# A change to a kernel

A Trainium2 kernel in raw Bass. Each change is traced through the code before it is run; then its result is given, and at the end why.

## The inputs

From the reference program:

~~~python
kernel_name = 'mk_metaformer_d1_conv_nchw256_r2_66d7ad'
_drawn_inputs = setup_inputs
def setup_inputs(seed: int=0):
    np.random.seed(seed)
    _w = jnp.asarray
    def _rec_inputs():
        import jax
        import jax.numpy as jnp
        _gk = jax.random.key(seed)
        x = -0.000125 + 0.9999 * jax.random.normal(jax.random.fold_in(_gk, 1), (32, 128, 32, 32), jnp.float32)
        return x
    x = _rec_inputs()
    def _L0_conv_setup():
        import jax, jax.numpy as jnp
        from jax import lax
        import numpy as np
        K = 3
        PAD = 1
        STRIDE = 1
        key = jax.random.key(seed)
        ks = jax.random.split(key, 6)
        b, c, h, w = (32, 128, 32, 32)
        dim = 128
        x = jax.random.normal(ks[0], (b, c, h, w), dtype=jnp.float32)
        w1 = jax.random.normal(ks[1], (dim * K * K, dim), dtype=jnp.float32) * 0.02
        b1 = jax.random.normal(ks[2], (dim * K * K,), dtype=jnp.float32) * 0.02
        w2 = jax.random.normal(ks[3], (dim * K * K, dim), dtype=jnp.float32) * 0.02
        b2 = jax.random.normal(ks[4], (dim * K * K,), dtype=jnp.float32) * 0.02
        bias = jnp.zeros((dim,), dtype=jnp.float32)
        return {'x': x, 'w1': w1, 'b1': b1, 'w2': w2, 'b2': b2, 'bias': bias}
    _L0_conv_all = _L0_conv_setup()
    _L0_conv_in = {k: v for k, v in _L0_conv_all.items() if k in ('w1', 'b1', 'w2', 'b2', 'bias')}
    del _L0_conv_all
    def _L0_ffn_setup():
        import jax, jax.numpy as jnp
        import numpy as np
        TOP_K = 2
        key = jax.random.key(seed)
        ks = jax.random.split(key, 4)
        B, L, D, H, E = (8, 2048, 128, 512, 8)
        s = 0.02
        return {'x': jax.random.normal(ks[0], (B, L, D), jnp.float32), 'Wg': jax.random.normal(ks[1], (D, E), jnp.float32) * s, 'bg': jnp.zeros((E,), jnp.float32), 'W1': jax.random.normal(ks[2], (E, D, H), jnp.float32) * s, 'b1': jnp.zeros((E, H), jnp.float32), 'W2': jax.random.normal(ks[3], (E, H, D), jnp.float32) * s, 'b2': jnp.zeros((E, D), jnp.float32)}
    _L0_ffn_all = _L0_ffn_setup()
    _L0_ffn_in = {k: v for k, v in _L0_ffn_all.items() if k in ('Wg', 'bg', 'W1', 'b1', 'W2', 'b2')}
    del _L0_ffn_all
    return {'x': x, 'L0_conv_w1': _L0_conv_in['w1'], 'L0_conv_b1': _L0_conv_in['b1'], 'L0_conv_w2': _L0_conv_in['w2'], 'L0_conv_b2': _L0_conv_in['b2'], 'L0_conv_bias': _L0_conv_in['bias'], 'L0_ffn_Wg': _L0_ffn_in['Wg'], 'L0_ffn_bg': _L0_ffn_in['bg'], 'L0_ffn_W1': _L0_ffn_in['W1'], 'L0_ffn_b1': _L0_ffn_in['b1'], 'L0_ffn_W2': _L0_ffn_in['W2'], 'L0_ffn_b2': _L0_ffn_in['b2']}
def setup_inputs(seed=0):
    import zlib
    import numpy as np
    out = dict(_drawn_inputs(seed))
    spreads = {'L0_conv_bias': (0.0, 0.33),
     'L0_ffn_bg': (0.0, 0.741),
     'L0_ffn_b1': (0.0, 0.8),
     'L0_ffn_b2': (0.0, 0.467)}
    factors = {'L0_ffn_Wg': 3.31, 'L0_ffn_W1': 6.1, 'L0_ffn_W2': 5.562}
    for name, (base, spread) in spreads.items():
        noise = np.random.default_rng([zlib.crc32(name.encode()), seed]).standard_normal(out[name].shape)
        drawn = base * np.exp(spread * noise) if base else spread * noise
        out[name] = jnp.asarray(drawn.astype(out[name].dtype))
    for name, factor in factors.items():
        out[name] = (out[name] * factor).astype(out[name].dtype)
    return out
~~~

## The kernel

This version passes the check below. Parts that the changes do not touch are left out, as marked.

~~~python
from contextlib import ExitStack
import concourse.bass as bass
from concourse import mybir
ALU = mybir.AluOpType
ACT = mybir.ActivationFunctionType
AX_X = mybir.AxisListType.X
F32 = mybir.dt.float32
F16 = mybir.dt.float16
BF16 = mybir.dt.bfloat16
I32 = mybir.dt.int32
U32 = mybir.dt.uint32
P = 128
TAPS = 9
# ... lines 14 to 18 left out
WSCALE = 64.0
class Chain:
    def __init__(self, eng, sem, per_round):
        self.eng, self.sem, self.per_round, self.base, self.n = eng, sem, per_round, 0, 0
    def begin(self, n):
        self.base, self.n = n * self.per_round, 0
# ... lines 25 to 34 left out
def conv_moe_block(nc, x, conv_w1, conv_b1, conv_w2, conv_b2, conv_bias, Wg, bg, W1, b1, W2, b2, out):
    NIMG, C, HH, WW = x.shape
    PIX = HH * WW
    NBLK = PIX // P
    NTOK = NIMG * PIX
    E, D, H = W1.shape
    HS = H // P
# ... lines 42 to 44 left out
    NU, NB2 = NIMG // 2, 2 * NBLK
# ... lines 46 to 49 left out
    G = E + 1
    DVE_TAPS = [k for k in range(TAPS) if k not in PE_TAPS]
    NPAIR = E * (E - 1) // 2
# ... lines 53 to 60 stand in the diff
    NT_COLS = -(-NT // P)
    RW = D + 5
    W_LO, W_HI, ID, NMR, RSTD = range(D, D + 5)
# ... lines 64 to 71 stand in the diff
    x_v = x.rearrange("n c h w -> n c (h w)")
    out_v = out.rearrange("n c h w -> n c (h w)")
    row = lambda v, n: v.rearrange("(a n) -> a n", a=1)
    with ExitStack() as ctx:
        def sb(name, shape, dt=F32, held=ctx):
            return held.enter_context(nc.sbuf_tensor(name, shape, dt))
        def psum(name, cols):
            return ctx.enter_context(nc.psum_tensor(name, [P, cols], F32))
        def sem(name):
            return ctx.enter_context(nc.semaphore(name))
        ones = sb("ones", [P, P])
        mean_w = sb("mean_w", [P, P])
        centre_w = sb("centre_w", [P, P])
        ident = sb("ident", [P, P])
# ... lines 86 to 89 left out
        eps_t = sb("eps_t", [P, 1])
# ... lines 91 to 106 stand in the diff
        cw = sb("cw", [P, 2, TAPS * P])
# ... lines 108 to 114 left out
        psA = psum("psA", 1024)
        psV = psum("psV", 1024)
        psT = psum("psT", 1024)
        psG = psum("psG", 512)
        psR = psum("psR", 512)
        R_CNT, R_TAP = NB2 * NPAIR, (NB2 + 1) * NPAIR
        assert R_TAP + 4 * TAPS <= 512 and NB2 * G <= 512
        psVar, psConv = psV[:, 0:HALF], psV[:, HALF:2 * HALF]
# ... lines 123 to 130 stand in the diff
        x_in = [sem(f"x_in{j}") for j in range(4)]
        xc_ready, sq_ready, var_ready, ln_ready, sd_ready = map(sem, ("xc_ready", "sq_ready", "var_ready", "ln_ready", "sd_ready"))
        l_ready, sum_ready = sem("l_ready"), sem("sum_ready")
        tap_ready, z_ready, ez_ready, taps_ready, diag_ready, conv_ready = map(
            sem, ("tap_ready", "z_ready", "ez_ready", "taps_ready", "diag_ready", "conv_ready"))
        cv_ready, x_used, x1_ready = map(sem, ("cv_ready", "x_used", "x1_ready"))
        tok_ready, stat_ready, ssq_ready, tln_ready, rstd_ready, kept = map(
            sem, ("tok_ready", "stat_ready", "ssq_ready", "tln_ready", "rstd_ready", "kept"))
        lg_ready, gap_ready, e2_ready, pairs_ready, rank_ready, idx_ready = map(
            sem, ("lg_ready", "gap_ready", "e2_ready", "pairs_ready", "rank_ready", "idx_ready"))
        rank_read, routed_ready = sem("rank_read"), sem("routed_ready")
        rows_out = [sem(f"rows_out{j}") for j in range(4)]
        ch_tap, ch_win, ch4, chb = map(sem, ("dve_tap_logits", "dve_window", "dve_s4", "dve_b"))
# ... lines 144 to 150 stand in the diff
        ye_in = [sem(f"ye_in{j}") for j in range(4)]
        yT_ready, o_ready = sem("yT_ready"), sem("o_ready")
        o_out = [sem(f"o_out{j}") for j in range(4)]
# ... lines 154 to 159 left out
        negm, rstd, nmr = ([sb(f"{n}{p}", [P, NB2]) for p in range(2)] for n in ("negm", "rstd", "nmr"))
# ... lines 161 to 165 left out
        base = sb("base", [P, NPAIR])
# ... lines 167 to 173 left out
        tab = sb("tab", [1, NT_COLS * P * TW], I32)
# ... lines 175 to 181 left out
        diag = [sb(f"diag{k}", [P, N_PE, P], held=phase_a) for k in range(2)]
# ... lines 183 to 197 stand in the diff
        img = lambda t: t[:, :].rearrange("p (h w) -> p h w", w=WW)
        spread = lambda t: t[:, :].unsqueeze(2).broadcast_to([P, NB2, E])
        per_blk = lambda t, n: t[:, :].unsqueeze(1).broadcast_to([P, NB2, n])
        FIRST, LAST = 6, NU - 2
        class Step:
# ... lines 203 to 213 left out
            def slot(self, stage):
                return (self.r - (stage - 1)) % 2
        def run_steps(eng, step):
            for s in range(FIRST):
                step(Step(s // 2, s % 2))
            with eng.Fori(FIRST // 2, LAST // 2, 1) as t:
                for r in range(2):
# ... lines 221 to 228 stand in the diff
            elif k < NPAIR:
                top = (k - NUP + 1) * CAP - 1
# ... lines 231 to 237 stand in the diff
            for free in o_out:
                sp.sem_inc(free, 16)
            def load(n, q):
                sp.dma_start(xb[q][:, :], x_v[n] if isinstance(n, int) else x_v[bass.ds(n, 1)].rearrange("a c m -> (a c) m")).then_inc(x_in[q], 16)
            load(0, 0)
            for dst, src in (
                (cw[:, 0, :], conv_w1.rearrange("(c k) j -> c (k j)", k=TAPS)),
                (cw[:, 1, :], conv_w2.rearrange("(c k) j -> c (k j)", k=TAPS)),
                (cb[:, 0, :], conv_b1.rearrange("(c k) -> c k", k=TAPS)),
# ... lines 247 to 264 stand in the diff
                    load(4 * t + j + 4, j)
            sp.wait_ge(tab_ready, 1)
            for k in range(NPAIR // 4):
                pad(sp, k)
# ... lines 269 to 272 left out
            sp.wait_ge(tab_out, 16)
            sp.dma_start(tab[:, :], tab_dram.rearrange("(a n) f -> a (n f)", a=1)).then_inc(tab_in, 16)
            sp.wait_ge(tab_in, 16)
            for j in range(4):
# ... lines 277 to 293 stand in the diff
            for j in range(4):
                load_e(0, j)
            with sp.Fori(1, NIMG // 4, 1) as t:
# ... lines 297 to 302 left out
        def _(pool):
            gp = nc.gpsimd
# ... lines 305 to 310 left out
            gp.memset(bias_sel[:, :], 0.0)
            gp.memset(zero28[:, :], 0.0)
            for j in range(4):
# ... lines 314 to 326 stand in the diff
                             pattern=[[1, P]], channel_multiplier=-1).then_inc(s_const, 1)
            routed = pool.alloc_register("routed")
            images = pool.alloc_register("images")
            tiles = pool.alloc_register("tiles")
            for reg in (routed, images, tiles):
                pool.reg_mov(reg, 0)
            with pool.Fori(0, NU // 2, 1) as t:
                for p in range(2):
                    pool.reg_alu(routed, routed, 1, ALU.add)
                    pool.reg_alu(images, images, 2, ALU.add)
                    pool.wait_ge(s_const, 3)
                    pool.wait_ge(routed_ready, routed)
                    pool.wait_ge(kept, images)
# ... lines 340 to 357 stand in the diff
            for n in range(5):
                act.wait_ge(s_setup_pe, n + 1)
                k = min(4, 2 * TAPS - 4 * n)
# ... lines 361 to 378 stand in the diff
                act.wait_ge(xc_ready, st_.count(1, 2, k + 1))
                if not st_.fixed or st_.t + st_.r + k > 0:
                    act.wait_ge(sum_ready, st_.count(1, 2, k))
                sc_.activation(sq[:, :], psA[:, :], ACT.Square).then_inc(sq_ready, 1)
# ... lines 383 to 422 left out
            def step(st_):
# ... lines 424 to 450 left out
                    square(st_.next(), 0)
# ... lines 452 to 511 stand in the diff
                    act.dma_start(out_v[bass.ds(4 * t + j, 1)].rearrange("a c m -> (a c) m"), oe[j][:, :]).then_inc(o_out[j], 16)
        @block.tensor
        def _(pe):
            te = nc.tensor
            pe.wait_ge(s_const, 3)
            pe.wait_ge(s_load, 16 * 8)
            for n in range(5):
                k = min(4, 2 * TAPS - 4 * n)
                if n >= 2:
                    pe.wait_ge(s_setup_act, n - 1)
                for m in range(k):
# ... lines 523 to 532 stand in the diff
                if h == 0:
                    pe.wait_ge(x_in[j], 16 * (st_.turns(1) + 1))
                    if not st_.fixed or st_.t + st_.r + k > 0:
                        pe.wait_ge(l_ready, st_.count(1, 2, k))
# ... lines 537 to 594 left out
            def step(st_):
# ... lines 596 to 619 left out
                for quarter in range(4):
# ... lines 621 to 624 left out
                        centre(st_.next(), 0, quarter - 2)
# ... lines 626 to 701 stand in the diff
                    pe.wait_ge(o_ready, 4 * t + j + 1)
                    for b in range(NBLK):
                        last = te.transpose((psA if j % 2 == 0 else psV)[:, b * P:(b + 1) * P], ye[j][:, b, :], ident[:, :])
                    last.then_inc(yT_ready, 1)
        @block.vector
        def _(dve):
            v = nc.vector
            dve.wait_ge(s_const, 3)
# ... lines 710 to 736 stand in the diff
            c4 = Chain(dve, ch4, 26)
            def norm(st_, k):
                j = 2 * st_.slot(1) + k
# ... lines 740 to 743 left out
            def tap_softmax(st_):
# ... lines 745 to 747 left out
                both = lambda t: t.unsqueeze(2).broadcast_to([P, TAPS, 2])
# ... lines 749 to 790 left out
            def choose(st_):
# ... lines 792 to 805 left out
                for a in range(E - 1):
                    n = E - 1 - a
                    last = v.scalar_tensor_tensor(out=pairs[:, :, OFF[a]:OFF[a] + n], in0=mh[:, :, a + 1:E], scalar=1.0 if a < UP_A else -1.0,
                                                  in1=mh[:, :, a:a + 1].broadcast_to([P, NB2, n]), op0=ALU.mult, op1=ALU.mult)
                last.then_inc(pairs_ready, 1)
            def weigh(st_):
                link = c4.link
                r_ = rows[st_.slot(4)]
# ... lines 814 to 818 left out
                link(v.tensor_tensor(dw[:, :], wa[:, :], wb[:, :], ALU.subtract))
                link(v.tensor_tensor(fd[:, :], flag[:, :], dw[:, :], ALU.mult))
# ... lines 821 to 827 stand in the diff
                c4.end()
# ... lines 829 to 841 left out
            def step(st_):
# ... lines 843 to 868 left out
                if st_.on(1):
# ... lines 870 to 877 stand in the diff
            dve.wait_ge(idx_ready, NU)
            v.tensor_copy(base_i[:, :], base[:, :]).then_inc(tab_ready, 1)
            link(v.tensor_tensor(cnt[:, :], base[:, :], pair_base[:, :], ALU.subtract))
# ... lines 881 to 908 left out
            for side, src in enumerate((ta, tb_)):
                link(v.tensor_scalar(t_off[:, :, side], src[:, :], float(EW), None, ALU.mult))
# ... lines 911 to 959 stand in the diff
                    dve.wait_ge(yT_ready, 4 * t + j + 1)
                    dve.wait_ge(o_out[j], 16 + 16 * t)
                    v.tensor_copy(oe[j][:, :], (psA if j % 2 == 0 else psV)[:, :]).then_inc(o_ready, 1)
# ... lines 963 to 983 left out
~~~

## The check

Each version is built for the chip and then run in the instruction-level simulator with its race detector on. The run must end, and the outputs must be finite and agree with the reference within bounds. A version can fail by a data race, a semaphore race, a deadlock, NaN or inf, wrong values, a read of memory that it has not written, or a refusal by the build. The simulator fills memory that was never written with NaN and refuses most reads of bytes that still belong to an earlier tile.

## Change 1, to the kernel above

~~~diff
--- before.py
+++ after.py
@@ -53,8 +53,7 @@
     UP_A = 2
     NUP = UP_A * (2 * E - UP_A - 1) // 2
     NREG = max(NUP, NPAIR - NUP)
-    T = 2 * P
-    TB = T // P
+    T = P
     CAP = NTOK + 2 * T
     OFF = [a * (2 * E - a - 1) // 2 for a in range(E - 1)]
     NT = NTOK // T + NPAIR
@@ -64,8 +63,10 @@
     TW, T_ROW, T_EXP, T_OFF = 8, 0, 1, 4
     O_1H, O_1L, O_2, O_B2 = 0, H, 2 * H, 4 * H
     EW = 4 * H + D
-    RING = 6
-    assert NT % RING == 0 and RING % 6 == 0
+    RING = 12
+    LOOPS = NT // RING - 1
+    AHEAD = 6
+    assert RING % 4 == 0 and LOOPS > 1
     rows_dram = nc.dram_tensor("rows_by_pair", [NREG * CAP + T, RW], F32).ap()
     y_dram = nc.dram_tensor("token_out", [NTOK, D], F32).ap()
     tab_dram = nc.dram_tensor("tile_table", [NT_COLS * P, TW], I32).ap()
@@ -91,16 +92,17 @@
         desc = sb("desc", [P, E])
         pair_base = sb("pair_base", [P, NPAIR])
         tile_no = sb("tile_no", [P, NT_COLS])
-        pad_rows = sb("pad_rows", [P, TB, RW])
+        pad_rows = sb("pad_rows", [P, RW])
         bias_sel = sb("bias_sel", [P, P], F16)
+        ident_h = sb("ident_h", [P, P], F16)
         stage = sb("stage", [P, E * H])
         wall = sb("wall", [P, E * EW], F16)
         wall_e = wall[:, :].rearrange("p (e w) -> p e w", w=EW)
         w2_e = wall_e[:, :, O_2:O_B2].rearrange("p e (s t d) -> p e s t d", s=HS, t=2)
         stage_1 = stage[:, :].rearrange("p (e h) -> p e h", e=E)
         stage_2 = stage[:, :].rearrange("p (e s d) -> p e s d", e=E, s=HS)
-        b1col = sb("b1col", [P, E * HS])
-        b1row = sb("b1row", [E * HS, P])
+        b1r = sb("b1r", [E, H])
+        b1n = sb("b1n", [E, H])
         b2st = sb("b2st", [P, E * D])
         b2_e = wall_e[:, :, O_B2:EW]
         b2low = sb("b2low", [P, E * D], F16)
@@ -123,8 +125,9 @@
         s_load = sem("weights_loaded")
         s_stage = sem("stage_loaded")
         s_const = sem("constants_made")
-        s_b2 = sem("b2_loaded")
+        s_b2, s_b1 = sem("b2_loaded"), sem("b1_negated")
         s_high, s_low = sem("weights_high"), sem("weights_low")
+        s_shift, s_shifted = sem("shift_products"), sem("weights_shifted")
         s_setup_pe = sem("setup_products")
         s_setup_act = sem("setup_act")
         s_setup_dve = sem("setup_dve")
@@ -144,7 +147,8 @@
         tab_ready, tab_out, tab_in, padded = map(sem, ("tab_ready", "tab_out", "tab_in", "padded"))
         row_in = [sem(f"row_in{r}") for r in range(RING)]
         y_out = [sem(f"y_out{r}") for r in range(RING)]
-        xn_done, ysum_done = sem("xn_done"), sem("ysum_done")
+        xn_done, row_seen = sem("xn_done"), sem("row_seen")
+        xt_done, turn_seen = sem("xt_done"), sem("turn_seen")
         xT_ready, xh_done, xl_done, h_ready, g_done, hi0_done, hi1_done, lo_done, y_ready, ya_done, yt_done = map(
             sem, ("xT_ready", "xh_done", "xl_done", "h_ready", "g_done", "hi0_done", "hi1_done", "lo_done", "y_ready",
                   "ya_done", "yt_done"))
@@ -183,15 +187,15 @@
         cv = [sb(f"cv{k}", [P, PIX], held=phase_a) for k in range(2)]
         rows = [sb(f"rows{p}", [P, NB2, RW], held=phase_a) for p in range(2)]
         phase_a.close()
-        rt = [sb(f"rt{r}", [P, TB, RW]) for r in range(RING)]
-        xn = [sb(f"xn{q}", [P, TB, D]) for q in range(2)]
-        xh = [sb(f"xh{q}", [P, T], F16) for q in range(2)]
-        xl = [sb(f"xl{q}", [P, T], F16) for q in range(2)]
-        g = [sb(f"g{q}", [P, HS * T]) for q in range(2)]
-        gh = [sb(f"gh{q}", [P, HS * T], F16) for q in range(2)]
-        gl = [sb(f"gl{q}", [P, HS * T], F16) for q in range(2)]
-        ya = [sb(f"ya{r}", [P, TB, 2 * D]) for r in range(RING)]
-        yt = [sb(f"yt{r}", [P, TB, D]) for r in range(RING)]
+        rt = [sb(f"rt{r}", [P, RW]) for r in range(RING)]
+        xn = [sb(f"xn{q}", [P, D]) for q in range(4)]
+        xs = [sb(f"xs{q}", [P, 2, D], F16) for q in range(4)]
+        xt = [sb(f"xt{q}", [P, 2, P], F16) for q in range(4)]
+        g = [[sb(f"g{side}{q}", [P, H]) for q in range(2)] for side in range(2)]
+        gh = [[sb(f"gh{side}{q}", [P, H], F16) for q in range(2)] for side in range(2)]
+        gl = [[sb(f"gl{side}{q}", [P, H], F16) for q in range(2)] for side in range(2)]
+        ya = [sb(f"ya{q}", [P, D]) for q in range(2)]
+        yt = [sb(f"yt{r}", [P, D]) for r in range(RING)]
         ye = [sb(f"ye{j}", [P, NBLK, D]) for j in range(4)]
         oe = [sb(f"oe{j}", [P, PIX]) for j in range(4)]
         inner = lambda j: lp[j][:, 1:1 + HH, 1:1 + WW]
@@ -221,8 +225,10 @@
                     step(Step(t, r))
             for s in range(LAST, NU + 3):
                 step(Step(s // 2, s % 2))
-        hbank = (psV, psT)
-        ybank = (psG, psR)
+        hbank = lambda side, r: (psA, psV)[side][:, H * (r % 2):H * (r % 2 + 1)]
+        xbank = lambda r: psT[:, 512 * (r % 2):512 * (r % 2) + P].bitcast(F16).rearrange("p (n t) -> p n t", n=2)
+        ybank = lambda side: (psG, psR)[side][:, 0:D]
+        shift_bank = [bank[:, half:half + H] for bank in (psA, psV, psT) for half in (0, 512)] + [psG[:, :], psR[:, :]]
         def pad(eng, k):
             if k < NUP:
                 first = eng.value_load(base_i[0:1, k:k + 1], min_val=k * CAP, max_val=k * CAP + NTOK)
@@ -231,7 +237,7 @@
                 first = eng.value_load(base_i[0:1, k:k + 1], min_val=top - NTOK, max_val=top) - (T - 1)
             else:
                 first = NREG * CAP
-            eng.dma_start(rows_dram[bass.ds(first, T), :].rearrange("(p b) f -> p b f", b=TB), pad_rows[:, :, :]).then_inc(padded, 16)
+            eng.dma_start(rows_dram[bass.ds(first, T), :], pad_rows[:, :]).then_inc(padded, 16)
         block = ctx.enter_context(nc.Block())
         @block.sync
         def _(sp):
@@ -247,18 +253,18 @@
                 (cb[:, 1, :], conv_b2.rearrange("(c k) -> c k", k=TAPS)),
                 (conv_b[:, :], conv_bias.rearrange("(c a) -> c a", a=1)),
                 (wg[:, :], Wg), (bgrow[:, :], row(bg, E)),
-                (b1row[:, :], b1.rearrange("e (s p) -> (e s) p", p=P)),
+                (b1r[:, :], b1),
             ):
                 sp.dma_start(dst, src).then_inc(s_load, 16)
             for j in range(1, 4):
                 load(j, j)
-            sp.dma_start(stage_1, W1.rearrange("e d h -> d e h")).then_inc(s_stage, 16)
+            sp.dma_start(stage_2, W2.rearrange("e (s p) d -> p e s d", p=P)).then_inc(s_stage, 16)
             sp.wait_ge(s_const, 1)
             b2_flat = b2.rearrange("(a e) d -> a (e d)", a=1)
             sp.dma_start(b2st[0:1, :], b2_flat).then_inc(s_b2, 16)
             sp.dma_start(b2st[32:33, :], b2_flat).then_inc(s_b2, 16)
             sp.wait_ge(s_low, 1)
-            sp.dma_start(stage_2, W2.rearrange("e (s p) d -> p e s d", p=P)).then_inc(s_stage, 16)
+            sp.dma_start(stage_1, W1.rearrange("e d h -> d e h")).then_inc(s_stage, 16)
             with sp.Fori(0, NIMG // 4 - 1, 1) as t:
                 for j in range(4):
                     sp.wait_ge(x_used, 4 * t + j + 1)
@@ -277,17 +283,21 @@
                 sp.wait_ge(rows_out[j], 16 * NBLK * (NIMG // 4))
             sp.wait_ge(padded, 16 * (NPAIR + 1))
             def load_rows(first, r):
-                sp.dma_start(rt[r][:, :, :], rows_dram[bass.ds(first, T), :].rearrange("(p b) f -> p b f", b=TB)).then_inc(row_in[r], 16)
+                sp.dma_start(rt[r][:, :], rows_dram[bass.ds(first, T), :]).then_inc(row_in[r], 16)
             for r in range(RING):
                 first = sp.value_load(tab[0:1, TW * r:TW * r + 1], min_val=0, max_val=NREG * CAP)
                 load_rows(first, r)
-            with sp.Fori(1, NT // RING, 1) as t:
+            with sp.Fori(1, LOOPS + 1, 1) as t:
                 for r in range(RING):
                     first = sp.value_load(tab[0:1, bass.ds((RING * t + r) * TW, 1)], min_val=0, max_val=NREG * CAP)
-                    sp.wait_ge(y_out[r], 16 * TB * t)
+                    sp.wait_ge(y_out[r], 16 * t)
                     load_rows(first, r)
+            for j in range(RING * (LOOPS + 1), NT):
+                first = sp.value_load(tab[0:1, TW * j:TW * j + 1], min_val=0, max_val=NREG * CAP)
+                sp.wait_ge(y_out[j % RING], 16 * (j // RING))
+                load_rows(first, j % RING)
             for r in range(RING):
-                sp.wait_ge(y_out[r], 16 * TB * (NT // RING))
+                sp.wait_ge(y_out[r], 16 * len(range(r, NT, RING)))
             def load_e(t, j):
                 n = 4 * t + j
                 sp.dma_start(ye[j][:, :, :], y_dram.rearrange("(n b p) d -> n p b d", b=NBLK, p=P)[bass.ds(n, 1)].rearrange("a p b d -> (a p) b d")).then_inc(ye_in[j], 16)
@@ -314,13 +324,13 @@
                 gp.memset(lp[j][:, :, :], 0.0)
             for p in range(2):
                 gp.iota(rows[p][:, :, ID].bitcast(I32), [[P, NB2]], base=(2 * p - 4) * PIX, channel_multiplier=1)
-            gp.memset(pad_rows[:, :, :], 0.0)
+            gp.memset(pad_rows[:, :], 0.0)
             gp.iota(desc[:, :], [[-1, E]], base=E, channel_multiplier=0, allow_small_or_imprecise_dtypes=True)
             gp.iota(tile_no[:, :], [[P, NT_COLS]], base=0, channel_multiplier=1, allow_small_or_imprecise_dtypes=True)
             gp.iota(pair_base[:, :], [[1, NPAIR]], base=0, channel_multiplier=0,
                     allow_small_or_imprecise_dtypes=True).then_inc(s_const, 1)
             pool.wait_ge(s_const, 2)
-            gp.iota(pad_rows[:, :, ID].bitcast(I32), [[0, TB]], base=NTOK, channel_multiplier=1)
+            gp.iota(pad_rows[:, ID:ID + 1].bitcast(I32), [[0, 1]], base=NTOK, channel_multiplier=1)
             gp.affine_select(out=ident[:, :], in_=ones[:, :], compare_op=ALU.is_equal, fill=0.0, base=0,
                              pattern=[[-1, P]], channel_multiplier=1)
             gp.affine_select(out=tri[:, :], in_=ones[:, :], compare_op=ALU.is_gt, fill=0.0, base=0,
@@ -340,18 +350,37 @@
                     for b in range(NB2):
                         gp.indirect_dma_start(rows_dram, bass.IndirectOffsetOnAxis(ap=idx[p][:, b:b + 1].bitcast(U32), axis=0),
                                               rows[p][:, b, :], None).then_inc(rows_out[2 * p + b // NBLK], 16)
-            with pool.Fori(0, NT // RING, 1) as t:
+            def normalise(j, r, t):
+                q = r % 4
+                pool.wait_ge(row_in[r % RING], 16 * (t + r // RING + 1))
+                pool.sem_inc(row_seen, 1)
+                gp.tensor_scalar(xn[q][:, :], rt[r % RING][:, 0:D], rt[r % RING][:, RSTD:RSTD + 1], rt[r % RING][:, NMR:NMR + 1], ALU.mult, ALU.add).then_inc(xn_done, 1)
+                pool.wait_ge(xn_done, j + 1)
+                if not isinstance(j, int) or j >= 4:
+                    pool.wait_ge(xT_ready, j - 3)
+                pool.sem_inc(turn_seen, 1)
+                gp.tensor_copy(xs[q][:, 0, :], xn[q][:, :]).then_inc(xh_done, 1)
+                pool.wait_ge(xh_done, j + 1)
+                gp.tensor_tensor(xs[q][:, 1, :], xn[q][:, :], xs[q][:, 0, :], ALU.subtract).then_inc(xl_done, 1)
+            def scatter(j, r):
+                pool.reg_alu(tiles, tiles, 2, ALU.add)
+                pool.wait_ge(s_const, 3)
+                pool.wait_ge(ya_done, tiles)
+                gp.indirect_dma_start(y_dram, bass.IndirectOffsetOnAxis(ap=rt[r][:, ID:ID + 1].bitcast(U32), axis=0),
+                                      yt[r][:, :], None, bounds_check=NTOK - 1, oob_is_err=False).then_inc(y_out[r], 16)
+            for j in range(AHEAD):
+                normalise(j, j, 0)
+            for j in range(RING):
+                normalise(j + AHEAD, j + AHEAD, 0)
+                scatter(j, j)
+            with pool.Fori(1, LOOPS, 1) as t:
                 for r in range(RING):
-                    pool.wait_ge(ya_done, 2 * (RING * t + r) + 4)
-                    gp.tensor_tensor(yt[r][:, :, :], ya[r][:, :, 0:D], ya[r][:, :, D:2 * D], ALU.add).then_inc(ysum_done, 1)
-                    pool.wait_ge(ysum_done, RING * t + r + 1)
-                    gp.tensor_tensor(yt[r][:, :, :], yt[r][:, :, :], rt[r][:, :, 0:D], ALU.add).then_inc(yt_done, 1)
-                    pool.reg_alu(tiles, tiles, 1, ALU.add)
-                    pool.wait_ge(s_const, 3)
-                    pool.wait_ge(yt_done, tiles)
-                    for b in range(TB):
-                        gp.indirect_dma_start(y_dram, bass.IndirectOffsetOnAxis(ap=rt[r][:, b, ID:ID + 1].bitcast(U32), axis=0),
-                                              yt[r][:, b, :], None, bounds_check=NTOK - 1, oob_is_err=False).then_inc(y_out[r], 16)
+                    normalise(RING * t + r + AHEAD, r + AHEAD, t)
+                    scatter(RING * t + r, r)
+            for j in range(RING * LOOPS, NT):
+                if j + AHEAD < NT:
+                    normalise(j + AHEAD, (j + AHEAD) % RING, (j + AHEAD) // RING)
+                scatter(j, j % RING)
         @block.scalar
         def _(act):
             sc_ = nc.scalar
@@ -361,18 +390,14 @@
                 sc_.activation(cwT[:, :, :, :].rearrange("p a k c -> p (a k) c")[:, 4 * n:4 * n + k, :],
                                (psA if n % 2 == 0 else psV)[:, 0:k * P].rearrange("p (k c) -> p k c", c=P), ACT.Copy).then_inc(s_setup_act, 1)
             act.wait_ge(s_setup_pe, 6)
-            sc_.activation(b1col[:, :], psG[:, 0:E * HS], ACT.Copy).then_inc(s_setup_act, 1)
             sc_.activation(bgb[:, :], psG[:, 64:64 + E], ACT.Copy).then_inc(s_setup_act, 1)
-            def split_weights(n):
-                act.wait_ge(s_stage, 16 * (n + 1))
-                if n == 0:
-                    sc_.activation(wall_e[:, :, O_1H:O_1L], stage_1, ACT.Copy, scale=WSCALE).then_inc(s_high, 1)
-                    act.wait_ge(s_b2, 32)
-                    sc_.activation(b2_e, b2st[:, :].rearrange("p (e d) -> p e d", e=E), ACT.Copy, scale=WSCALE).then_inc(s_high, 1)
-                else:
-                    for e in range(E):
-                        last = sc_.activation(w2_e[:, e, :, 0, :], stage_2[:, e, :, :], ACT.Copy, scale=WSCALE)
-                    last.then_inc(s_high, 1)
+            def split_weights():
+                act.wait_ge(s_stage, 16)
+                for e in range(E):
+                    last = sc_.activation(w2_e[:, e, :, 0, :], stage_2[:, e, :, :], ACT.Copy, scale=WSCALE)
+                last.then_inc(s_high, 1)
+                act.wait_ge(s_b2, 32)
+                sc_.activation(b2_e, b2st[:, :].rearrange("p (e d) -> p e d", e=E), ACT.Copy, scale=WSCALE).then_inc(s_high, 1)
             act.wait_ge(s_const, 3)
             sc_.add_instruction(mybir.InstLoadActFuncSet(name=nc.get_next_instruction_name(), act_func_set_id=EXP_LN_TABLES, ins=[], outs=[]))
             def square(st_, k):
@@ -452,60 +477,50 @@
                 if st_.on(1):
                     act.wait_ge(z_ready, st_.count(1, 1, 1))
                     sc_.activation(ez[:, :, :], zd[:, :, :], ACT.Exp).then_inc(ez_ready, 1)
-                if st_.fixed and 2 * st_.t + st_.r < 2:
-                    split_weights(st_.r)
+                if st_.first:
+                    split_weights()
             run_steps(act, step)
             act.wait_ge(tab_ready, 1)
             for k in range(NPAIR // 2 + 1, NPAIR + 1):
                 pad(act, k)
-            act.wait_ge(tab_in, 16)
-            def normalise(j, r, t):
-                q = r % 2
-                act.wait_ge(row_in[r], 16 * (t + 1))
+            for e in range(E):
+                act.wait_ge(s_shifted, e + 1)
+                sc_.activation(wall_e[:, e, O_1H:O_1L], stage_1[:, e, :], ACT.Copy, scale=WSCALE).then_inc(s_high, 1)
+            def high(j, r):
+                act.wait_ge(xT_ready, j + 1)
+                if not isinstance(j, int) or j >= 4:
+                    act.wait_ge(h_ready, 2 * j - 6)
+                sc_.activation(xt[r % 4][:, :, :], xbank(r), ACT.Copy).then_inc(xt_done, 1)
+            def gelu(j, side, r):
+                act.wait_ge(h_ready, 2 * j + side + 1)
                 if not isinstance(j, int) or j >= 2:
-                    act.wait_ge(xT_ready, j - 1)
-                for b in range(TB):
-                    last = sc_.activation(xn[q][:, b, :], rt[r][:, b, 0:D], ACT.Identity, bias=rt[r][:, b, NMR:NMR + 1], scale=rt[r][:, b, RSTD:RSTD + 1])
-                last.then_inc(xn_done, 1)
-            def high(j, q):
-                act.wait_ge(xT_ready, j + 1)
-                sc_.activation(xh[q][:, :], psA[:, 512 * q:512 * q + T], ACT.Copy).then_inc(xh_done, 1)
-            def gelu(j, side):
-                at = TW * j + T_EXP + side
-                e = act.value_load(tab[0:1, at:at + 1] if isinstance(j, int) else tab[0:1, bass.ds(at, 1)], min_val=0, max_val=E - 1)
-                act.wait_ge(h_ready, 2 * j + side + 1)
-                if not isinstance(j, int) or j >= 1:
-                    act.wait_ge(lo_done, 2 * j + side - 1)
-                for s in range(HS):
-                    last = sc_.activation(g[side][:, s * T:(s + 1) * T], hbank[side][:, s * T:(s + 1) * T], ACT.Gelu,
-                                          bias=b1col[:, bass.ds(e * HS + s, 1)], scale=1.0 / WSCALE)
-                last.then_inc(g_done, 1)
+                    act.wait_ge(lo_done, 2 * j + side - 3)
+                sc_.activation(g[side][r % 2][:, :], hbank(side, r), ACT.Gelu, scale=1.0 / WSCALE).then_inc(g_done, 1)
                 if side == 1:
                     act.wait_ge(g_done, 2 * j + 2)
-                    if not isinstance(j, int) or j >= 1:
-                        act.wait_ge(y_ready, 2 * j)
-                    sc_.activation(gh[1][:, :], g[1][:, :], ACT.Copy).then_inc(hi1_done, 1)
-            normalise(0, 0, 0)
-            normalise(1, 1, 0)
-            high(0, 0)
-            high(1, 1)
-            normalise(2, 2, 0)
-            gelu(0, 0)
-            gelu(0, 1)
-            def dstep(j, r, t):
-                if not isinstance(j, int) or j + 1 < NT:
-                    gelu(j + 1, 0)
-                if not isinstance(j, int) or j + 2 < NT:
-                    high(j + 2, r % 2)
-                if not isinstance(j, int) or j + 3 < NT:
-                    normalise(j + 3, (r + 3) % RING, t + (r + 3) // RING)
-                if not isinstance(j, int) or j + 1 < NT:
-                    gelu(j + 1, 1)
-            with act.Fori(0, NT // RING - 1, 1) as t:
+                    if not isinstance(j, int) or j >= 2:
+                        act.wait_ge(y_ready, 2 * j - 2)
+                    sc_.activation(gh[1][r % 2][:, :], g[1][r % 2][:, :], ACT.Copy).then_inc(hi1_done, 1)
+            def dstep(j, r):
+                last = isinstance(j, int)
+                if not last or j + 2 < NT:
+                    gelu(j + 2, 0, r)
+                if not last or j + 4 < NT:
+                    high(j + 4, r)
+                if not last or j + 2 < NT:
+                    gelu(j + 2, 1, r)
+            for j in range(4):
+                high(j, j)
+            for j in range(2):
+                gelu(j, 0, j)
+                gelu(j, 1, j)
+            for j in range(RING):
+                dstep(j, j)
+            with act.Fori(1, LOOPS, 1) as t:
                 for r in range(RING):
-                    dstep(RING * t + r, r, t)
-            for r in range(RING):
-                dstep(NT - RING + r, r, NT // RING - 1)
+                    dstep(RING * t + r, r)
+            for j in range(RING * LOOPS, NT):
+                dstep(j, j)
             with act.Fori(0, NIMG // 4, 1) as t:
                 for j in range(4):
                     act.wait_ge(o_ready, 4 * t + j + 3)
@@ -523,10 +538,9 @@
                     a, tap = divmod(4 * n + m, TAPS)
                     last = te.transpose((psA if n % 2 == 0 else psV)[:, m * P:(m + 1) * P], cw[:, a, tap * P:(tap + 1) * P], ident[:, :])
                 last.then_inc(s_setup_pe, 1)
-            te.transpose(psG[:, 0:E * HS], b1row[:, :], ident[0:E * HS, 0:E * HS])
             te.matmul(psG[:, 64:64 + E], ones[0:1, :], bgrow[:, :], start=True, stop=True)
             te.matmul(psG[:, 128:128 + E], mean_w[:, :], wg[:, :], start=True, stop=True).then_inc(s_setup_pe, 1)
-            pe.wait_ge(s_setup_act, 7)
+            pe.wait_ge(s_setup_act, 6)
             pe.wait_ge(s_setup_dve, 2)
             def centre(st_, k, h):
                 j = 2 * st_.slot(1) + k
@@ -626,76 +640,85 @@
                     if st_.on(1):
                         tap_logits(st_, quarter)
             run_steps(pe, step)
+            pe.wait_ge(s_stage, 32)
+            pe.wait_ge(s_b1, 1)
+            pe.wait_ge(cv_ready, 2 * NIMG)
+            pe.wait_ge(l_ready, NIMG)
+            pe.wait_ge(kept, NIMG)
+            pe.wait_ge(lg_ready, NU)
+            pe.wait_ge(idx_ready, NU)
+            for e in range(E):
+                te.matmul(shift_bank[e], ones[:, :], stage_1[:, e, :], start=True, stop=False)
+                te.matmul(shift_bank[e], ident[0:E, e:e + 1].broadcast_to([E, P]), b1n[:, :], start=False, stop=True).then_inc(s_shift, 1)
             pe.wait_ge(tab_in, 16)
-            pe.wait_ge(s_low, 3)
-            pe.wait_ge(idx_ready, NU)
-            off = [[pe.alloc_register(f"off{q}{side}") for side in range(2)] for q in range(3)]
-            def experts(j, q):
+            pe.wait_ge(s_low, 2 + E)
+            off = [[pe.alloc_register(f"off{q}{side}") for side in range(2)] for q in range(4)]
+            def experts(j, r):
                 at = TW * j + T_OFF
-                pe.load(off[q], tab[0:1, at:at + 2] if isinstance(j, int) else tab[0:1, bass.ds(at, 2)])
-            def weights(q, side):
-                return pe.snap(off[q][side], min_val=0, max_val=(E - 1) * EW)
+                pe.load(off[r % 4], tab[0:1, at:at + 2] if isinstance(j, int) else tab[0:1, bass.ds(at, 2)])
+            def weights(r, side):
+                return pe.snap(off[r % 4][side], min_val=0, max_val=(E - 1) * EW)
             def turn_rows(j, r):
-                pe.wait_ge(xn_done, j + 1)
+                pe.wait_ge(xl_done, j + 1)
                 if not isinstance(j, int) or j >= 2:
-                    pe.wait_ge(xl_done, j - 1)
-                    pe.wait_ge(xh_done, j - 1)
-                for b in range(TB):
-                    last = te.transpose(psA[:, 512 * (r % 2) + b * P:512 * (r % 2) + (b + 1) * P], xn[r % 2][:, b, :], ident[:, :])
+                    pe.wait_ge(xt_done, j - 1)
+                for n in range(2):
+                    last = te.transpose(xbank(r)[:, n, :], xs[r % 4][:, n, :], ident_h[:, :])
                 last.then_inc(xT_ready, 1)
-            def up(j, side, q, o):
-                w = weights(o, side)
-                pe.wait_ge(xh_done, j + 1)
-                pe.wait_ge(xl_done, j + 1)
+            def up(j, side, r):
+                w = weights(r, side)
+                pe.wait_ge(xt_done, j + 1)
+                if not isinstance(j, int) or j >= 2:
+                    pe.wait_ge(g_done, 2 * j + side - 3)
+                for s in range(HS):
+                    out_ = hbank(side, r)[:, s * P:(s + 1) * P]
+                    high = wall[:, bass.ds(w + (O_1H + s * P), P)]
+                    te.matmul(out_, high, xt[r % 4][:, 0, :], start=True, stop=False)
+                    te.matmul(out_, high, xt[r % 4][:, 1, :], start=False, stop=False)
+                    last = te.matmul(out_, wall[:, bass.ds(w + (O_1L + s * P), P)], xt[r % 4][:, 0, :], start=False, stop=True)
+                last.then_inc(h_ready, 1)
+            def down(j, side, r):
+                w = weights(r, side)
+                bank = ybank(side)
                 if not isinstance(j, int) or j >= 1:
-                    pe.wait_ge(g_done, 2 * j + side - 1)
-                for s in range(HS):
-                    out_ = hbank[side][:, s * T:(s + 1) * T]
-                    high = wall[:, bass.ds(w + (O_1H + s * P), P)]
-                    te.matmul(out_, high, xh[q][:, :], start=True, stop=False)
-                    te.matmul(out_, high, xl[q][:, :], start=False, stop=False)
-                    last = te.matmul(out_, wall[:, bass.ds(w + (O_1L + s * P), P)], xh[q][:, :], start=False, stop=True)
-                last.then_inc(h_ready, 1)
-            def down(j, side, o):
-                w = weights(o, side)
+                    pe.wait_ge(ya_done, 2 * j + side - 1)
+                te.matmul(bank, bias_sel[:, :], wall[:, bass.ds(w + O_B2, D)], start=True, stop=False)
                 pe.wait_ge(lo_done, 2 * j + side + 1)
                 pe.wait_ge((hi0_done, hi1_done)[side], j + 1)
-                pe.wait_ge(ya_done, 2 * j + side + 1)
-                bank = ybank[side]
                 for s in range(HS):
-                    both = wall[:, bass.ds(w + (O_2 + 2 * s * D), 2 * D)]
                     high = wall[:, bass.ds(w + (O_2 + 2 * s * D), D)]
-                    for b in range(TB):
-                        lhs = slice(s * T + b * P, s * T + (b + 1) * P)
-                        te.matmul(bank[:, 2 * b * D:2 * (b + 1) * D], gh[side][:, lhs], both, start=(s == 0 and b == 0), stop=False, skip_group_check=True)
-                        te.matmul(bank[:, 2 * b * D:(2 * b + 1) * D], gl[side][:, lhs], high, start=False, stop=False, skip_group_check=True)
-                bias = wall[:, bass.ds(w + O_B2, D)]
-                for b in range(TB):
-                    last = te.matmul(bank[:, 2 * b * D:(2 * b + 1) * D], bias_sel[:, :], bias, start=False, stop=(b == TB - 1), skip_group_check=True)
+                    low = wall[:, bass.ds(w + (O_2 + (2 * s + 1) * D), D)]
+                    toks = slice(s * P, (s + 1) * P)
+                    te.matmul(bank, gh[side][r % 2][:, toks], high, start=False, stop=False)
+                    te.matmul(bank, gh[side][r % 2][:, toks], low, start=False, stop=False)
+                    last = te.matmul(bank, gl[side][r % 2][:, toks], high, start=False, stop=(s == HS - 1))
                 last.then_inc(y_ready, 1)
-            experts(0, 0)
-            experts(1, 1)
-            turn_rows(0, 0)
-            turn_rows(1, 1)
-            up(0, 0, 0, 0)
-            up(0, 1, 0, 0)
             def dstep(j, r):
-                more, q = not isinstance(j, int), r % 2
-                if more or j + 1 < NT:
-                    up(j + 1, 0, 1 - q, (r + 1) % 3)
-                if more or j + 2 < NT:
-                    turn_rows(j + 2, r)
-                down(j, 0, r % 3)
-                if more or j + 2 < NT:
-                    experts(j + 2, (r + 2) % 3)
-                if more or j + 1 < NT:
-                    up(j + 1, 1, 1 - q, (r + 1) % 3)
-                down(j, 1, r % 3)
-            with pe.Fori(0, NT // RING - 1, 1) as t:
+                last = isinstance(j, int)
+                if not last or j + 2 < NT:
+                    up(j + 2, 0, r + 2)
+                if not last or j + 3 < NT:
+                    experts(j + 3, r + 3)
+                if not last or j + 4 < NT:
+                    turn_rows(j + 4, r + 4)
+                down(j, 0, r)
+                if not last or j + 2 < NT:
+                    up(j + 2, 1, r + 2)
+                down(j, 1, r)
+            for j in range(4):
+                turn_rows(j, j)
+            for j in range(3):
+                experts(j, j)
+            for j in range(2):
+                up(j, 0, j)
+                up(j, 1, j)
+            for j in range(RING):
+                dstep(j, j)
+            with pe.Fori(1, LOOPS, 1) as t:
                 for r in range(RING):
                     dstep(RING * t + r, r)
-            for r in range(RING):
-                dstep(NT - RING + r, r)
+            for j in range(RING * LOOPS, NT):
+                dstep(j, j)
             with pe.Fori(0, NIMG // 4, 1) as t:
                 for j in range(4):
                     pe.wait_ge(ye_in[j], 16 * (t + 1))
@@ -710,27 +733,25 @@
             v.memset(bias_sel[0:1, :], 1.0)
             v.memset(bias_sel[32:33, :], 1.0)
             v.tensor_copy(tri_b[:, :], tri[:, :])
+            v.tensor_copy(ident_h[:, :], ident[:, :])
             v.tensor_tensor(centre_w[:, :], ident[:, :], mean_w[:, :], ALU.subtract)
             v.tensor_scalar(pair_base[:, 0:NUP], pair_base[:, 0:NUP], float(CAP), None, ALU.mult)
             v.tensor_scalar(pair_base[:, NUP:NPAIR], pair_base[:, NUP:NPAIR], float(CAP), float(CAP * (1 - NUP) - 1), ALU.mult, ALU.add).then_inc(s_setup_dve, 1)
             dve.wait_ge(s_setup_dve, 1)
             v.tensor_copy(base[:, :], pair_base[:, :])
-            dve.wait_ge(s_setup_act, 7)
+            dve.wait_ge(s_setup_act, 6)
+            v.tensor_scalar(b1n[:, :], b1r[:, :], -1.0, None, ALU.mult).then_inc(s_b1, 1)
             v.memset(wgc[:, E:G], 1.0 / D)
             v.tensor_tensor(wgc[:, 0:E], wg[:, :], psG[:, 128:128 + E], ALU.subtract).then_inc(s_setup_dve, 1)
-            def split_weights(n):
-                if n == 0:
-                    dve.wait_ge(s_high, 1)
-                    v.scalar_tensor_tensor(out=wall_e[:, :, O_1L:O_2], in0=stage_1, scalar=WSCALE, in1=wall_e[:, :, O_1H:O_1L], op0=ALU.mult, op1=ALU.subtract).then_inc(s_low, 1)
-                    dve.wait_ge(s_high, 2)
-                    v.scalar_tensor_tensor(out=b2low[:, :].rearrange("p (e d) -> p e d", e=E), in0=b2st[:, :].rearrange("p (e d) -> p e d", e=E), scalar=WSCALE, in1=b2_e, op0=ALU.mult, op1=ALU.subtract).then_inc(s_setup_dve, 1)
-                    dve.wait_ge(s_setup_dve, 3)
-                    v.tensor_copy(b2_e[32:33], b2low[32:33, :].rearrange("p (e d) -> p e d", e=E)).then_inc(s_low, 1)
-                else:
-                    dve.wait_ge(s_high, 3)
-                    for e in range(E):
-                        last = v.scalar_tensor_tensor(out=w2_e[:, e, :, 1, :], in0=stage_2[:, e, :, :], scalar=WSCALE, in1=w2_e[:, e, :, 0, :], op0=ALU.mult, op1=ALU.subtract)
-                    last.then_inc(s_low, 1)
+            def split_weights():
+                dve.wait_ge(s_high, 1)
+                for e in range(E):
+                    last = v.scalar_tensor_tensor(out=w2_e[:, e, :, 1, :], in0=stage_2[:, e, :, :], scalar=WSCALE, in1=w2_e[:, e, :, 0, :], op0=ALU.mult, op1=ALU.subtract)
+                last.then_inc(s_low, 1)
+                dve.wait_ge(s_high, 2)
+                v.scalar_tensor_tensor(out=b2low[:, :].rearrange("p (e d) -> p e d", e=E), in0=b2st[:, :].rearrange("p (e d) -> p e d", e=E), scalar=WSCALE, in1=b2_e, op0=ALU.mult, op1=ALU.subtract).then_inc(s_setup_dve, 1)
+                dve.wait_ge(s_setup_dve, 3)
+                v.tensor_copy(b2_e[32:33], b2low[32:33, :].rearrange("p (e d) -> p e d", e=E)).then_inc(s_low, 1)
             sd_count = dve.alloc_register("sd_count")
             c_tap = Chain(dve, ch_tap, 6)
             c_win = Chain(dve, ch_win, len(DVE_TAPS) - 1)
@@ -821,7 +842,7 @@
                 dve.wait_ge(kept, st_.count(4, 2, 2))
                 link(v.tensor_tensor(r_[:, :, W_LO], wb[:, :], fd[:, :], ALU.add))
                 link(v.tensor_tensor(r_[:, :, W_HI], wa[:, :], fd[:, :], ALU.subtract))
-                v.tensor_copy(r_[:, :, NMR], nmr[st_.slot(4)][:, :])
+                v.tensor_scalar(r_[:, :, NMR], nmr[st_.slot(4)][:, :], 1.0, None, ALU.add)
                 link(v.tensor_copy(r_[:, :, RSTD], rstd[st_.slot(4)][:, :]))
                 dve.wait_ge(idx_ready, st_.count(4, 1, 1))
                 v.tensor_scalar(r_[:, :, ID].bitcast(I32), r_[:, :, ID].bitcast(I32), 4 * PIX, None, ALU.add).then_inc(routed_ready, 1)
@@ -870,8 +891,8 @@
                     tap_softmax(st_)
                 if st_.on(2):
                     add_image(st_, 1)
-                if st_.fixed and 2 * st_.t + st_.r < 2:
-                    split_weights(st_.r)
+                if st_.first:
+                    split_weights()
             run_steps(dve, step)
             cb_ = Chain(dve, chb, 0)
             link = cb_.link
@@ -911,49 +932,48 @@
                 link(v.tensor_copy(tabt[:, :, T_EXP + side], src[:, :]))
             link(v.tensor_copy(tabt[:, :, T_OFF:T_OFF + 2], t_off[:, :, :]))
             v.tensor_copy(tabt[:, :, T_ROW], trow[:, :]).then_inc(tab_ready, 1)
-            def low(j, q):
-                dve.wait_ge(xh_done, j + 1)
-                v.tensor_tensor(xl[q][:, :], psA[:, 512 * q:512 * q + T], xh[q][:, :], ALU.subtract).then_inc(xl_done, 1)
-            def split(j, side):
-                if not isinstance(j, int) or j >= 1:
-                    dve.wait_ge(y_ready, 2 * j + side - 1)
+            for e in range(E):
+                dve.wait_ge(s_shift, e + 1)
+                v.scalar_tensor_tensor(out=stage_1[:, e, :], in0=shift_bank[e], scalar=-1.0 / D, in1=stage_1[:, e, :], op0=ALU.mult, op1=ALU.add).then_inc(s_shifted, 1)
+            for e in range(E):
+                dve.wait_ge(s_high, 2 + e + 1)
+                v.scalar_tensor_tensor(out=wall_e[:, e, O_1L:O_2], in0=stage_1[:, e, :], scalar=WSCALE, in1=wall_e[:, e, O_1H:O_1L], op0=ALU.mult, op1=ALU.subtract).then_inc(s_low, 1)
+            def split(j, side, r):
+                q = r % 2
+                if not isinstance(j, int) or j >= 2:
+                    dve.wait_ge(y_ready, 2 * j + side - 3)
                 if side == 0:
                     dve.wait_ge(g_done, 2 * j + 1)
-                    v.tensor_copy(gh[0][:, :], g[0][:, :]).then_inc(hi0_done, 1)
+                    v.tensor_copy(gh[0][q][:, :], g[0][q][:, :]).then_inc(hi0_done, 1)
                 dve.wait_ge((hi0_done, hi1_done)[side], j + 1)
-                v.tensor_tensor(gl[side][:, :], g[side][:, :], gh[side][:, :], ALU.subtract).then_inc(lo_done, 1)
+                v.tensor_tensor(gl[side][q][:, :], g[side][q][:, :], gh[side][q][:, :], ALU.subtract).then_inc(lo_done, 1)
             def combine(j, side, r):
+                slot, q = r % RING, r % 2
                 dve.wait_ge(y_ready, 2 * j + side + 1)
-                for b in range(TB):
-                    bank = ybank[side][:, 2 * b * D:2 * (b + 1) * D]
-                    if side == 0:
-                        last = v.tensor_scalar(ya[r][:, b, :], bank, rt[r][:, b, W_LO:W_LO + 1], None, ALU.mult)
-                    else:
-                        if b == 0:
-                            dve.wait_ge(ya_done, 2 * j + 3)
-                        last = v.scalar_tensor_tensor(out=ya[r][:, b, :], in0=bank, scalar=rt[r][:, b, W_HI:W_HI + 1], in1=ya[r][:, b, :],
-                                                      op0=ALU.mult, op1=ALU.add)
-                last.then_inc(ya_done, 1)
-            dve.sem_inc(ya_done, 2)
-            low(0, 0)
-            low(1, 1)
-            split(0, 0)
-            split(0, 1)
+                if side == 0:
+                    v.scalar_tensor_tensor(out=ya[q][:, :], in0=ybank(0), scalar=rt[slot][:, W_LO:W_LO + 1], in1=rt[slot][:, 0:D],
+                                           op0=ALU.mult, op1=ALU.add).then_inc(ya_done, 1)
+                else:
+                    dve.wait_ge(ya_done, 2 * j + 1)
+                    v.scalar_tensor_tensor(out=yt[slot][:, :], in0=ybank(1), scalar=rt[slot][:, W_HI:W_HI + 1], in1=ya[q][:, :],
+                                           op0=ALU.mult, op1=ALU.add).then_inc(ya_done, 1)
             def dstep(j, r):
-                more = not isinstance(j, int)
-                if more or j + 1 < NT:
-                    split(j + 1, 0)
-                if more or j + 2 < NT:
-                    low(j + 2, r % 2)
+                last = isinstance(j, int)
+                if not last or j + 1 < NT:
+                    split(j + 1, 0, r + 1)
                 combine(j, 0, r)
-                if more or j + 1 < NT:
-                    split(j + 1, 1)
+                if not last or j + 1 < NT:
+                    split(j + 1, 1, r + 1)
                 combine(j, 1, r)
-            with dve.Fori(0, NT // RING - 1, 1) as t:
+            split(0, 0, 0)
+            split(0, 1, 0)
+            for j in range(RING):
+                dstep(j, j)
+            with dve.Fori(1, LOOPS, 1) as t:
                 for r in range(RING):
                     dstep(RING * t + r, r)
-            for r in range(RING):
-                dstep(NT - RING + r, r)
+            for j in range(RING * LOOPS, NT):
+                dstep(j, j)
             dve.sem_inc(o_ready, 2)
             with dve.Fori(0, NIMG // 4, 1) as t:
                 for j in range(4):
~~~

### Trace

1. Hunks in order.
- `T` 256→128, `TB` gone; `NT` = 32768/128 + 28 = 284, `NT_COLS` = 3. `RING = 12`, `LOOPS` = 22, `AHEAD = 6`.
- SBUF: `pad_rows` flat; `ident_h`, `b1r`, `b1n` new; `b1col`, `b1row` gone; row, `xs`, `xt`, `g`, `gh`, `gl`, `ya`, `yt` reshaped.
- Semaphores `s_b1`, `s_shift`, `s_shifted`, `row_seen`, `turn_seen`, `xt_done` added; `ysum_done` gone.
- PSUM roles: `hbank` in psA/psV, `xbank` in psT, `ybank` in psG/psR, `shift_bank` over all eight.
- SP: W2 loads first, then W1; new ring loads with a tail.
- Pool: normalise and split rows, scatter.
- ACT: split of W2 and b2, later W1; `high`, `gelu`.
- PE: shift products, f16 transposes, `up`, `down`.
- DVE: `b1n`, NMR plus 1, shift, low parts, `split`, `combine`.

2. Algebra. The row gets `NMR` + 1, so Pool forms x̂+1. `shift_bank[e]` receives `ones`ᵀ·W1 = S, plus `ident[0:E, e:e+1].broadcast_to([E, P])` against `b1n`, which picks row e: −b1. DVE writes W1 − (S − b1)/D. Is the result W1ᵀx̂ + b1? Summed against x̂+1, with Σx̂ = 0: W1ᵀx̂ + S − (S−b1)·D/D = W1ᵀx̂ + b1. Gelu therefore needs no bias. Pad rows hold zeros for RSTD and NMR and an ID of at least NTOK, which `bounds_check` drops. Closed.

3. Setup counts. `s_load` has cw twice, cb twice, conv_b, wg, bgrow, b1r = 8, matching `16 * 8`. `s_setup_pe` = 5+1 = 6. `s_setup_act` = 5+1 = 6, and both waits now say 6. `b1n` is computed after that wait, hence after the load. `s_setup_dve` still reaches 2 with `wgc` and 3 with `b2low`. `ident_h` is written before the increment to 1 on the strict FIFO Vector queue; PE waits for 2.

4. Stage reuse. ACT copies W2 high (`s_high` 1) and b2 (2). DVE writes W2 low (`s_low` 1) and b2 low (2). SP overwrites `stage` after `s_low` ≥ 1, which follows both readers of W2. Only b2st is read afterwards. PE waits `s_stage` 32, so W1 has landed. `st_.first` selects this step; the body of Step is left out, so its definition cannot be checked.

5. Shift products. Does another engine still read one of the eight banks? PE waits `cv_ready` 64, `l_ready` 32, `kept` 32, `lg_ready` and `idx_ready` 16. `l_ready` uses `count(1, 2, k)` and `kept` uses `count(4, 2, 2)`, two per step over 16 steps, so 32 is reachable. The increments of `cv_ready` and `lg_ready` are in left-out lines; 64 agrees with `psConv` being half an image. DVE waits `s_shift` e+1, ACT `s_shifted` e+1, DVE `s_high` 3+e, and PE `s_low` 10 = 2+8. Every shift bank has been read before the first expert write. Each bank has its own group, opened by start=True, as the Trainium skill's PSUM page asks. The operands are fp32, and 512 columns are exactly one bank.

6. Ring on SP. First 12 tiles; loop t=1..22 gives tiles 12..275; tail 276..283 waits `16 * (j // 12)` = 368 on slots 0..7. Final waits are 384 for slots 0..7 and 368 for the rest. Counts agree with one scatter per tile.

7. Pool. Prologue normalises 0..5, then j=0..11 normalises 6..17. Tile 12 uses slot 0 with row_in ≥ 32; its load needs y_out[0] ≥ 16, from scatter 0 already issued. The loop t=21, r=11 normalises 252+17 = 269; the tail at 264 starts at 270 and ends at 283. `xs[q]` is overwritten after xT_ready ≥ j−3, so tile j−4 was transposed. Copy and subtraction have completion waits between them, and each Pool core touches its own partitions. `tiles` advances by 2, matching two `ya_done` per tile with the old initial increment removed. `row_seen` and `turn_seen` have no waiter, harmless. Can the scatter's slot be reloaded early? The load waits on its y_out. DVE's next write of `yt[slot]` follows that load through row_in, Pool, PE and ACT. Closed.

8. Transposes. `xbank` is 128 fp32 columns viewed as 256 f16, one bank per parity. A 2-byte transpose writes pairs into aligned words (PSUM page); runs are 128 elements, even and aligned, so data lands right. Input, identity and output are all F16. PE waits xt_done ≥ j−1, which is `high(j−2)` on this bank. `high` waits h_ready ≥ 2j−6, the second `up` of j−4, before reusing `xt`. No collision remains.

9. `up` and gelu. `hbank` alternates halves, one bank each. `up(j,side)` waits g_done ≥ 2j+side−3, exactly gelu(j−2, side). gelu waits lo_done for j−2 before overwriting `g`; `gh[1]` waits y_ready ≥ 2j−2, `down(j−2,1)`. The four s groups share a bank, but each completes before the next start clears the bits.

10. `down` and combine. The bias matmul starts the bank after ya_done ≥ 2j+side−1, combine(j−1, side). High·high, high·low and low·high terms all accumulate to the same 128 columns, the sum previously taken as two halves. `combine` has one PSUM input and one SBUF input, legal on Vector. Side 1 waits ya_done ≥ 2j+1 for `ya`. The residual `rt[:, 0:D]` is added once, on side 0.

11. Deadlock test at j=0. PE `up(2,0)` needs xt_done 3 and g_done 1, both from ACT's prologue. `turn_rows(4)` needs xl_done 5, and Pool has six ready. ACT `gelu(2,0)` needs lo_done 1, `split(0,0)`. ACT `high(4)` needs xT_ready 5, from PE before `down(0,0)`. `gelu(2,1)` finishes by waiting for y_ready 2, which needs PE `up(2,1)` with g_done ≥ 2, then `down(0,1)` with lo_done 2: met. A middle trip, t=10, r=5, j=125: `high(129)` needs h_ready 252, `up(125,1)`, done at PE dstep 123. Pool's normalise of 131 needs xT_ready 128, transposed at PE dstep 123. No cycle. At the end, guards against `NT` stop `up` at 283; `experts` with four register pairs keeps j+3 apart from j, j+1 and j+2.

12. Memory. The reused region: rows 6384 before and after, `xs`+`xt` 4096 against 2048, `ya` 1024 against 12288, the rest equal; it shrinks by 9216. Permanent buffers grow by about 7 KiB (`b1r`, `b1n`, `tab`, `ident_h`). The total with phase A cannot be formed from the printed lines. Phase A readers are fenced as before: the first row load follows the table, rows_out and padded waits. The final psA/psV transposes follow `down(283,1)` and its lo_done 568, hence all gelus.

13. Weighing. No fault was found. The riskiest new access is the PE write to all eight banks by `shift_bank`, closed by the five waits before it and by `s_low` ≥ 2+E after it. Remaining doubt lies in the left-out count of `cv_ready`, `st_.first`, the table arithmetic under the new `T`, and phase A space. The forecast is a pass.

Verdict before the run: it passes the check (chance of passing: 77 in 100).

### Result

The version passed the check. It also gave the right result on a Trainium2 chip.

## Why change 1 passed

A near version failed with a data race:

~~~text
PsumBankConflict: PSUM bank conflict (core 0): PE WRITE(psG) and the earlier DVE READ(psG) both use PSUM bank 6, partitions 0-31, and nothing orders them: the earlier instruction is DVE instruction #1187 and engine PE is only synchronized with DVE instructions through #1184.
[cut]
~~~

From that version to this one (the hunks that bear on the fault; 2 others are left out):

~~~diff
--- before.py
+++ after.py
@@ -228,5 +228,5 @@
         hbank = lambda side, r: (psA, psV)[side][:, H * (r % 2):H * (r % 2 + 1)]
         xbank = lambda r: psT[:, 512 * (r % 2):512 * (r % 2) + P].bitcast(F16).rearrange("p (n t) -> p n t", n=2)
-        ybank = lambda side, r: (psG, psR)[side][:, D * (r % 2):D * (r % 2 + 1)]
+        ybank = lambda side: (psG, psR)[side][:, 0:D]
         shift_bank = [bank[:, half:half + H] for bank in (psA, psV, psT) for half in (0, 512)] + [psG[:, :], psR[:, :]]
         def pad(eng, k):
@@ -678,7 +680,7 @@
             def down(j, side, r):
                 w = weights(r, side)
-                bank = ybank(side, r)
-                if not isinstance(j, int) or j >= 2:
-                    pe.wait_ge(ya_done, 2 * j + side - 3)
+                bank = ybank(side)
+                if not isinstance(j, int) or j >= 1:
+                    pe.wait_ge(ya_done, 2 * j + side - 1)
                 te.matmul(bank, bias_sel[:, :], wall[:, bass.ds(w + O_B2, D)], start=True, stop=False)
                 pe.wait_ge(lo_done, 2 * j + side + 1)
@@ -950,9 +952,9 @@
                 dve.wait_ge(y_ready, 2 * j + side + 1)
                 if side == 0:
-                    v.scalar_tensor_tensor(out=ya[q][:, :], in0=ybank(0, r), scalar=rt[slot][:, W_LO:W_LO + 1], in1=rt[slot][:, 0:D],
+                    v.scalar_tensor_tensor(out=ya[q][:, :], in0=ybank(0), scalar=rt[slot][:, W_LO:W_LO + 1], in1=rt[slot][:, 0:D],
                                            op0=ALU.mult, op1=ALU.add).then_inc(ya_done, 1)
                 else:
                     dve.wait_ge(ya_done, 2 * j + 1)
-                    v.scalar_tensor_tensor(out=yt[slot][:, :], in0=ybank(1, r), scalar=rt[slot][:, W_HI:W_HI + 1], in1=ya[q][:, :],
+                    v.scalar_tensor_tensor(out=yt[slot][:, :], in0=ybank(1), scalar=rt[slot][:, W_HI:W_HI + 1], in1=ya[q][:, :],
                                            op0=ALU.mult, op1=ALU.add).then_inc(ya_done, 1)
             def dstep(j, r):
~~~

The place easiest to break is the reuse of psG and psR, since `ybank(side)` gives one bank per side to every tile. `combine(j-1, side)` raises `ya_done` to 2j+side−1, and `down(j, side)` opens with `pe.wait_ge(ya_done, 2 * j + side - 1)`. So the first matmul waits for the read of that bank.

The near version split each bank by columns with `D * (r % 2)` and waited only for `2 * j + side - 3`, from j = 2. That protects the columns of tile j−2, but tile j−1 may still be being read in the same bank. The message reports PE WRITE(psG) against DVE READ(psG), bank 6.

It names ids, not calls; the likely pair is the bias matmul of `down(1, 0)`, which had no `ya_done` wait, and `combine(0, 0)`. The order printed fits: `split(0, 1)` is one instruction (#1184, known to PE by `lo_done` 2), `split(1, 0)` two, then `combine(0, 0)`, #1187.

The deciding rule is the skill's PSUM page: two engines must be ordered by bank and quadrant, and disjoint columns still collide. The message applies the same rule. The wait is the cure; keeping the columns alternate under it was not run.

The trace in hindsight. The forecast was right. Step 10 decided it: it ties the bias matmul to `combine(j−1, side)` by `ya_done`, recounted as 2j−1 and 2j. Step 13 ranked the `shift_bank` writes as riskiest, while the near run broke at `down`. Steps 4, 5 and 13 left `st_.first`, `cv_ready`, `lg_ready`, the table arithmetic and phase A space open on left-out lines; the pass settles them for the check, and the chip run gave the right result.

To carry over. When a PSUM bank is alternated between tiles by columns, check that the writer waits for the other engine's latest read anywhere in that bank, not only of its own columns.
